# A change to a kernel

A Trainium2 kernel in Tile for eight cores. Each change is traced through the code before it is run; then its result is given, and at the end why.

## The reference

~~~python
import numpy as np
import jax
import jax.numpy as jnp
def _softmax(x, axis=-1):
    return jax.nn.softmax(x, axis=axis)
def _gelu(x):
    return jax.nn.gelu(x, approximate=True)
def _silu(x):
    return jax.nn.silu(x)
def _sigmoid(x):
    return jax.nn.sigmoid(x)
def _layernorm(x, axis=-1, eps=1e-05):
    m = jnp.mean(x, axis=axis, keepdims=True)
    v = jnp.var(x, axis=axis, keepdims=True)
    return (x - m) / jnp.sqrt(v + eps)
def _scatter_add(tgt, idx, src, axis=0):
    return tgt.at[idx].add(src)
def _segment_sum(src, seg, n):
    return jax.ops.segment_sum(src, seg, n)
kernel_name = 'mk_adj_resnorm_d2_adj_r2_282e44'
def setup_float32(seed: int=0):
    np.random.seed(seed)
    _w = jnp.asarray
    def _rec_inputs():
        import jax
        import jax.numpy as jnp
        _gk = jax.random.key(0)
        x = -0.0002928 + 1 * jax.random.normal(jax.random.fold_in(_gk, 1), (8, 1024, 128), jnp.float32)
        _a = jax.random.bernoulli(jax.random.fold_in(_gk, 2), 0.00390625, (1024, 1024))
        _a = jnp.logical_or(_a, jnp.swapaxes(_a, -1, -2))
        _a = jnp.logical_or(_a, jnp.eye(1024, dtype=bool))
        _af = _a.astype(jnp.float32)
        _af = _af * jax.random.uniform(jax.random.fold_in(_gk, 3), (1024, 1024), jnp.float32, 0.05, 1)
        adj = _af
        return (x, adj)
    x, adj = _rec_inputs()
    def _L0_gnn_setup():
        import jax, jax.numpy as jnp
        import numpy as np
        N = 2048
        NFEAT, NHID, NCLASS = (128, 256, 128)
        B = 4
        def _slconv(x, adj, S, W):
            support = jnp.einsum('bnf,fh->bnh', x, W)
            weighting = adj * S
            return jnp.einsum('nm,bmh->bnh', weighting, support)
        key = jax.random.key(0)
        ks = jax.random.split(key, 6)
        x = jax.random.normal(ks[0], (B, N, NFEAT), dtype=jnp.float32)
        adj = jax.random.uniform(ks[1], (N, N), dtype=jnp.float32)
        S = jnp.ones((N, N), dtype=jnp.float32)
        W1 = jax.random.normal(ks[2], (NFEAT, NHID), dtype=jnp.float32) / np.sqrt(NFEAT)
        W2 = jax.random.normal(ks[3], (NHID, 2 * NHID), dtype=jnp.float32) / np.sqrt(NHID)
        W3 = jax.random.normal(ks[4], (2 * NHID, NCLASS), dtype=jnp.float32) / np.sqrt(2 * NHID)
        return {'x': x, 'adj': adj, 'S': S, 'W1': W1, 'W2': W2, 'W3': W3}
    _L0_gnn_all = _L0_gnn_setup()
    _L0_gnn_in = {k: v for k, v in _L0_gnn_all.items() if k in ('W1', 'W2', 'W3')}
    del _L0_gnn_all
    def _L1_gnn_setup():
        import jax, jax.numpy as jnp
        import numpy as np
        B, T, D, H = (64, 1024, 128, 128)
        MAX_SKIP = 4
        def _lstm_last(Wih, Whh, bih, bhh, xs):
            N, _, Hd = xs.shape
            bias = bih + bhh
            def step(carry, x_t):
                h, c = carry
                g = x_t @ Wih.T + h @ Whh.T + bias
                i, f, gg, o = jnp.split(g, 4, axis=-1)
                c = jax.nn.sigmoid(f) * c + jax.nn.sigmoid(i) * jnp.tanh(gg)
                h = jax.nn.sigmoid(o) * jnp.tanh(c)
                return ((h, c), None)
            init = (jnp.zeros((N, Hd), xs.dtype), jnp.zeros((N, Hd), xs.dtype))
            (h_last, _), _ = jax.lax.scan(step, init, jnp.swapaxes(xs, 0, 1))
            return h_last
        key = jax.random.key(0)
        ks = jax.random.split(key, 8)
        s = 0.05
        x = jax.random.normal(ks[0], (B, T, D), jnp.float32)
        adj = jax.random.uniform(ks[1], (T, T), jnp.float32) / T
        Wg0 = jax.random.normal(ks[2], (D, H), jnp.float32) * s
        bg0 = jnp.zeros((H,), jnp.float32)
        Wg1 = jax.random.normal(ks[3], (H, H), jnp.float32) * s
        bg1 = jnp.zeros((H,), jnp.float32)
        Wih = jax.random.normal(ks[4], (MAX_SKIP, 4 * H, H), jnp.float32) * s
        Whh = jax.random.normal(ks[5], (MAX_SKIP, 4 * H, H), jnp.float32) * s
        bih = jax.random.normal(ks[6], (MAX_SKIP, 4 * H), jnp.float32) * s
        bhh = jax.random.normal(ks[7], (MAX_SKIP, 4 * H), jnp.float32) * s
        return dict(x=x, adj=adj, Wg0=Wg0, bg0=bg0, Wg1=Wg1, bg1=bg1, Wih=Wih, Whh=Whh, bih=bih, bhh=bhh)
    _L1_gnn_all = _L1_gnn_setup()
    _L1_gnn_in = {k: v for k, v in _L1_gnn_all.items() if k in ('Wg0', 'bg0', 'Wg1', 'bg1', 'Wih', 'Whh', 'bih', 'bhh')}
    del _L1_gnn_all
    return {'x': x, 'adj': adj, 'L0_gnn_W1': _L0_gnn_in['W1'], 'L0_gnn_W2': _L0_gnn_in['W2'], 'L0_gnn_W3': _L0_gnn_in['W3'], 'L1_gnn_Wg0': _L1_gnn_in['Wg0'], 'L1_gnn_bg0': _L1_gnn_in['bg0'], 'L1_gnn_Wg1': _L1_gnn_in['Wg1'], 'L1_gnn_bg1': _L1_gnn_in['bg1'], 'L1_gnn_Wih': _L1_gnn_in['Wih'], 'L1_gnn_Whh': _L1_gnn_in['Whh'], 'L1_gnn_bih': _L1_gnn_in['bih'], 'L1_gnn_bhh': _L1_gnn_in['bhh']}
def reference_float32(x, adj, L0_gnn_W1, L0_gnn_W2, L0_gnn_W3, L1_gnn_Wg0, L1_gnn_bg0, L1_gnn_Wg1, L1_gnn_bg1, L1_gnn_Wih, L1_gnn_Whh, L1_gnn_bih, L1_gnn_bhh):
    import jax
    import jax.numpy as jnp
    def _L0_gnn_ref(x, adj, S, W1, W2, W3):
        import jax, jax.numpy as jnp
        import numpy as np
        N = 2048
        NFEAT, NHID, NCLASS = (128, 256, 128)
        B = 4
        def _slconv(x, adj, S, W):
            support = jnp.einsum('bnf,fh->bnh', x, W)
            weighting = adj * S
            return jnp.einsum('nm,bmh->bnh', weighting, support)
        h = jax.nn.relu(_slconv(x, adj, S, W1))
        h = jax.nn.relu(_slconv(h, adj, S, W2))
        return _slconv(h, adj, S, W3)
    def _L1_gnn_ref(x, adj, Wg0, bg0, Wg1, bg1, Wih, Whh, bih, bhh):
        import jax, jax.numpy as jnp
        import numpy as np
        B, T, D, H = (64, 1024, 128, 128)
        MAX_SKIP = 4
        def _lstm_last(Wih, Whh, bih, bhh, xs):
            N, _, Hd = xs.shape
            bias = bih + bhh
            def step(carry, x_t):
                h, c = carry
                g = x_t @ Wih.T + h @ Whh.T + bias
                i, f, gg, o = jnp.split(g, 4, axis=-1)
                c = jax.nn.sigmoid(f) * c + jax.nn.sigmoid(i) * jnp.tanh(gg)
                h = jax.nn.sigmoid(o) * jnp.tanh(c)
                return ((h, c), None)
            init = (jnp.zeros((N, Hd), xs.dtype), jnp.zeros((N, Hd), xs.dtype))
            (h_last, _), _ = jax.lax.scan(step, init, jnp.swapaxes(xs, 0, 1))
            return h_last
        h = jax.nn.relu(jnp.einsum('ts,bsh->bth', adj, x @ Wg0 + bg0))
        h = jax.nn.relu(jnp.einsum('ts,bsh->bth', adj, h @ Wg1 + bg1))
        Bv, Tv, Hd = h.shape
        for p in range(1, MAX_SKIP + 1):
            nw = Tv // p
            wins = h[:, :nw * p, :].reshape(Bv * nw, p, Hd)
            last = _lstm_last(Wih[p - 1], Whh[p - 1], bih[p - 1], bhh[p - 1], wins)
            idx = jnp.arange(nw) * p + (p - 1)
            h = h.at[:, idx, :].set(last.reshape(Bv, nw, Hd))
        return h
    x = _layernorm(x + _L0_gnn_ref(x, adj, adj, L0_gnn_W1, L0_gnn_W2, L0_gnn_W3), axis=-1)
    x = _layernorm(x + _L1_gnn_ref(x, adj, L1_gnn_Wg0, L1_gnn_bg0, L1_gnn_Wg1, L1_gnn_bg1, L1_gnn_Wih, L1_gnn_Whh, L1_gnn_bih, L1_gnn_bhh), axis=-1)
    return x
_drawn_inputs = setup_float32
def setup_float32(seed=0):
    import zlib
    import numpy as np
    out = dict(_drawn_inputs(seed))
    spreads = {'L1_gnn_bg0': (0.0, 0.1), 'L1_gnn_bg1': (0.0, 0.487)}
    factors = {'L1_gnn_Whh': 8.0, 'L1_gnn_bih': 3.003, 'L1_gnn_bhh': 3.059}
    for name, (base, spread) in spreads.items():
        noise = np.random.default_rng([zlib.crc32(name.encode()), seed]).standard_normal(out[name].shape)
        drawn = base * np.exp(spread * noise) if base else spread * noise
        out[name] = jnp.asarray(drawn.astype(out[name].dtype))
    for name, factor in factors.items():
        out[name] = (out[name] * factor).astype(out[name].dtype)
    return out
def setup_inputs():
    return {k: jnp.asarray(v).astype(jnp.bfloat16) for k, v in setup_float32(0).items()}
def reference(**inputs):
    out = reference_float32(**{k: v.astype(jnp.float32) for k, v in inputs.items()})
    return jax.tree.map(lambda v: v.astype(jnp.bfloat16), out)
~~~

## The kernel

This version passes the check below.

~~~python
from contextlib import ExitStack
import concourse.bass as bass
import concourse.tile as tile
from concourse import mybir
from concourse.replica_groups import get_cc_xor_peer_info
ENG = mybir.EngineType
BF = mybir.dt.bfloat16
F32 = mybir.dt.float32
ACT = mybir.ActivationFunctionType
ALU = mybir.AluOpType
PSUM = bass.MemoryType.PSUM
P = 128
EPS = 1e-5
STREAMS = ((0, 384), (384, 768), (768, 1024))
GATES = (1, 0, 3, 2)
def input_shard_spec():
    return {"x": (("core_a", "core_b", "hbm"), None, None)}
def kernel(tc, ins, outs):
    nc = tc.nc
    out = outs[0]
    x, adj = ins["x"], ins["adj"]
    with (
        tc.tile_pool(name="const", bufs=1) as const,
        tc.tile_pool(name="work", bufs=2) as work,
        tc.tile_pool(name="cell", bufs=4) as cell,
    ):
        ones = const.tile([P, 512], BF, name="ones")
        nc.vector.memset(ones[:], 1.0)
        xs = const.tile([P, 8, P], BF, name="xs")
        for hf in range(2):
            nc.scalar.dma_start(
                out=xs[:, hf * 4:hf * 4 + 4, :], in_=x[0, hf * 512:hf * 512 + 512].rearrange("(t p) f -> p t f", p=P)
            )
        w1 = const.tile([P, 256], BF, name="w1")
        nc.scalar.dma_start(out=w1[:], in_=ins["L0_gnn_W1"][:, :])
        at = const.tile([P, 8, 1024], BF, name="at")
        wt = const.tile([P, 8, 1024], BF, name="wt")
        for nt in range(8):
            nc.sync.dma_start_transpose(
                out=at[:, :, nt * P:(nt + 1) * P], in_=adj[nt * P:(nt + 1) * P, :]
            )
        w2 = const.tile([P, 2, 512], BF, name="w2")
        nc.sync.dma_start(out=w2[:], in_=ins["L0_gnn_W2"].rearrange("(k p) h -> p k h", p=P))
        w3 = const.tile([P, 4, P], BF, name="w3")
        nc.sync.dma_start(out=w3[:], in_=ins["L0_gnn_W3"].rearrange("(k p) h -> p k h", p=P))
        wg = []
        for l in range(2):
            t = const.tile([P, P], BF, name=f"wg{l}")
            nc.sync.dma_start(out=t[:], in_=ins[f"L1_gnn_Wg{l}"][:, :])
            wg.append(t)
        bg0 = const.tile([P, P], BF, name="bg0")
        nc.sync.dma_start(out=bg0[:], in_=ins["L1_gnn_bg0"].rearrange("(o h) -> o h", o=1).to_broadcast([P, P]))
        bg1 = const.tile([P, P], BF, name="bg1")
        nc.gpsimd.memset(bg1[:], 0.0)
        nc.sync.dma_start(out=bg1[0:1, :], in_=ins["L1_gnn_bg1"].rearrange("(o h) -> o h", o=1))
        wihT = const.tile([P, 1, 2048], BF, name="wihT")
        whhT = const.tile([P, 1, 1536], BF, name="whhT")
        nc.sync.dma_start_transpose(out=wihT[:], in_=ins["L1_gnn_Wih"].rearrange("s g h -> (s g) h"))
        nc.sync.dma_start_transpose(out=whhT[:], in_=ins["L1_gnn_Whh"][1:4].rearrange("s g h -> (s g) h"))
        bias = const.tile([P, 2048], BF, name="bias")
        nc.gpsimd.memset(bias[:], 0.0)
        nc.sync.dma_start(out=bias[0:1, :], in_=ins["L1_gnn_bih"].rearrange("(o s) g -> o (s g)", o=1))
        nc.sync.dma_start(out=bias[1:2, :], in_=ins["L1_gnn_bhh"].rearrange("(o s) g -> o (s g)", o=1))
        mhalf = const.tile([P, 8], F32, name="mhalf")
        nc.vector.memset(mhalf[:], -0.5)
        frac = const.tile([P, 1], BF, name="frac")
        nc.vector.memset(frac[:], 1.0 / P)
        ident = const.tile([P, P], BF, name="ident")
        nc.gpsimd.memset(ident[:], 1.0)
        nc.gpsimd.affine_select(
            out=ident[:], in_=ident[:], pattern=[[-1, P]], base=0, channel_multiplier=1,
            compare_op=ALU.is_equal, fill=0.0,
        )
        warm = work.tile([P, 1], BF, name="warm")
        nc.scalar.activation(warm[:], ones[:, 0:1], ACT.Sigmoid)
        mine = [const.tile([P, 2 + (i < 2), P], BF, name=f"mine{i}") for i in range(3)]
        every = [const.tile([P, 8, 2 + (i < 2), P], BF, name=f"every{i}") for i in range(3)]
        for t in every:
            nc.gpsimd.memset(t[:].rearrange("p a b c -> p (a b c)"), 0.0)
        def centered(t, k, name):
            s = work.tile([P, k], F32, name="s" + name)
            for i in range(0, k, 2):
                nc.vector.tensor_reduce(
                    out=s[:, i:i + 2], in_=t[:, i:i + 2, :], axis=mybir.AxisListType.X, op=ALU.add, negate=True
                )
            nc.vector.tensor_scalar_mul(out=s[:], in0=s[:], scalar1=1.0 / P)
            c = const.tile([P, k, P], BF, name="c" + name)
            nc.gpsimd.tensor_tensor(
                out=c[:], in0=t[:], in1=s[:].rearrange("p (k o) -> p k o", o=1).to_broadcast([P, k, P]), op=ALU.add
            )
            return c
        x1 = const.tile([P, 8, P], BF, name="x1")
        yb = const.tile([P, 1024], BF, name="yb")
        sq = const.tile([P, 1024], BF, name="sq")
        u0 = const.tile([P, 8, P], BF, name="u0")
        rstd = const.tile([P, 8], F32, name="rstd")
        toss = const.tile([P, 2], F32, name="toss")
        h0T = const.tile([P, 1024], BF, name="h0T")
        u1 = const.tile([P, 8, P], BF, name="u1")
        x1T = const.tile([P, 1024], BF, name="x1T")
        epst = const.tile([P, 1], F32, name="epst")
        nc.vector.memset(epst[:], EPS)
        cmat = const.tile([P, P], BF, name="cmat")
        nc.gpsimd.tensor_scalar(out=cmat[:], in0=ident[:], scalar1=1.0 / P, scalar2=None, op0=ALU.subtract)
        H = const.tile([P, 1024], BF, name="H")
        last = const.tile([P, 256], BF, name="last")
        psum = ExitStack()
        banks = psum.enter_context(tc.tile_pool(name="banks", bufs=8, space=PSUM))
        if True:
            free = [banks.tile([P, 512], F32, name="bank") for _ in range(8)]
            a2p = [[free.pop(0) for nh in range(2)] for c in range(2)]
            def mm():
                free.append(free.pop(0))
                return free[-1]
            ps = mm()
            for i in range(8):
                nc.tensor.matmul(ps[:], lhsT=ones[:, :P], rhs=ones[:], start=True, stop=True)
            h1 = const.tile([P, 8, 256], BF, name="h1")
            def layer2(i):
                for nh in range(i // 4 + 1):
                    hi = min(i + 1, nh * 4 + 4)
                    for c in range(2):
                        nc.tensor.matmul(
                            a2p[c][nh][:, :hi * P - nh * 512], lhsT=h1[:, i, c * P:(c + 1) * P],
                            rhs=wt[:, i, nh * 512:hi * P], start=i == nh * 4, stop=i == 7, skip_group_check=True,
                        )
                    if nh == i // 4:
                        for mt in range(i):
                            for c in range(2):
                                nc.tensor.matmul(
                                    a2p[c][nh][:, i * P - nh * 512:(i + 1) * P - nh * 512],
                                    lhsT=h1[:, mt, c * P:(c + 1) * P], rhs=wt[:, mt, i * P:(i + 1) * P],
                                    start=False, stop=False, skip_group_check=True,
                                )
            manual = ExitStack()
            manual.enter_context(tc.manual_schedule(engines={ENG.PE, ENG.Activation, ENG.DVE, ENG.Pool}))
            a1s = [None] * 8
            def layer1(nt):
                ns = slice(nt * P, (nt + 1) * P)
                nc.vector.tensor_tensor(out=wt[:, :, ns], in0=at[:, :, ns], in1=at[:, :, ns], op=ALU.mult)
                ps = mm()
                for mt in range(8):
                    nc.tensor.matmul(ps[:, :P], lhsT=xs[:, mt, :], rhs=wt[:, mt, ns], start=mt == 0, stop=mt == 7)
                a1s[nt] = work.tile([P, P], BF, name="a1")
                nc.scalar.activation(a1s[nt][:], ps[:, :P], ACT.Copy)
            def expand1(nt):
                ps = mm()
                nc.tensor.matmul(ps[:, :256], lhsT=a1s[nt][:], rhs=w1[:], start=True, stop=True)
                nc.scalar.activation(h1[:, nt, :], ps[:, :256], ACT.Relu)
            for nt in range(8):
                layer1(nt)
                if nt:
                    expand1(nt - 1)
                if nt > 1:
                    layer2(nt - 2)
            expand1(7)
            layer2(6)
            layer2(7)
            xc = centered(xs, 8, "x")
            w3c = centered(w3, 4, "w")
            s3 = const.tile([P, 8, P], BF, name="s3")
            a2 = const.tile([P, 2, 1024], BF, name="a2")
            h2 = const.tile([P, 4, 1024], BF, name="h2")
            def evac_relu(eng, out, ps):
                if eng:
                    nc.vector.tensor_scalar_max(out=out, in0=ps, scalar1=0.0)
                else:
                    nc.scalar.activation(out, ps, ACT.Relu)
            def evac(eng, out, ps):
                if eng:
                    nc.vector.tensor_copy(out=out, in_=ps)
                else:
                    nc.scalar.activation(out, ps, ACT.Copy)
            def hidden(nh, hcs):
                ns = slice(nh * 512, nh * 512 + 512)
                for hc in hcs:
                    ps = mm()
                    for k in range(2):
                        nc.tensor.matmul(ps[:], lhsT=w2[:, k, hc * P:(hc + 1) * P], rhs=a2[:, k, ns], start=k == 0, stop=k == 1)
                    evac_relu(hc % 2, h2[:, hc, ns], ps[:])
            def support(nh):
                ps = mm()
                for q in range(4):
                    nt = nh * 4 + q
                    for k in range(4):
                        nc.tensor.matmul(
                            ps[:, q * P:(q + 1) * P], lhsT=h2[:, k, nt * P:(nt + 1) * P], rhs=w3c[:, k, :],
                            start=k == 0, stop=k == 3,
                        )
                evac(1 - nh, s3[:, nh * 4:nh * 4 + 4, :], ps[:].rearrange("p (a b) -> p a b", a=4))
            def aggregate(pt, lhs, w, lo, hi, mts, start=False):
                for mt in mts:
                    nc.tensor.matmul(
                        pt, lhsT=lhs[:, mt, :], rhs=w[:, mt, lo:hi], start=start and mt == 0, stop=mt == 7,
                        skip_group_check=True,
                    )
            for nh in range(2):
                for c in range(2):
                    evac(c, a2[:, c, nh * 512:nh * 512 + 512], a2p[c][nh][:])
            free += [t for pair in a2p for t in pair]
            hidden(0, range(4))
            hidden(1, range(4))
            support(0)
            support(1)
            nc.scalar.activation(toss[:, 0:1], s3[:, 4, 0:1], ACT.Sqrt, bias=epst[:], scale=0.0)
        yp = [None] * 4
        def third(nh, m0):
            for g in range(2):
                q = nh * 2 + g
                if m0 == 0:
                    yp[q] = mm()[:, :256]
                    for i in range(2):
                        nc.tensor.matmul(
                            yp[q][:, i * P:i * P + P], lhsT=xc[:, q * 2 + i, :], rhs=ident[:], start=i == 0, stop=False,
                            skip_group_check=True,
                        )
                aggregate(yp[q], s3, wt, q * 256, q * 256 + 256, range(m0, m0 + 4))
        def squares(q):
            nc.scalar.activation(sq[:, q * 256:q * 256 + 256], yp[q], ACT.Square)
        def plain(eng, q):
            evac(eng, yb[:, q * 256:q * 256 + 256], yp[q])
        def scale(nh):
            ts = slice(nh * 4, nh * 4 + 4)
            vp = mm()
            for q in range(4):
                lo = nh * 512 + q * P
                nc.tensor.matmul(vp[:, q:q + 1], lhsT=sq[:, lo:lo + P], rhs=frac[:], start=True, stop=True)
            nc.scalar.activation(rstd[:, ts], vp[:, :4], ACT.Sqrt, bias=epst[:])
            nc.vector.reciprocal(out=rstd[:, ts], in_=rstd[:, ts])
        def first_weights(nh):
            ps = mm()
            for q in range(4):
                lo = nh * 512 + q * P
                nc.tensor.matmul(ps[:, q * P:(q + 1) * P], lhsT=yb[:, lo:lo + P], rhs=wg[0][:], start=True, stop=True)
            for q in range(4):
                nt = nh * 4 + q
                nc.vector.scalar_tensor_tensor(
                    out=u0[:, nt, :], in0=ps[:, q * P:(q + 1) * P], scalar=rstd[:, nt:nt + 1], in1=bg0[:],
                    op0=ALU.mult, op1=ALU.add,
                )
        def residual_rows(nh):
            ts = slice(nh * 4, nh * 4 + 4)
            ps = mm()
            for q in range(4):
                lo = nh * 512 + q * P
                nc.tensor.matmul(ps[:, q * P:(q + 1) * P], lhsT=yb[:, lo:lo + P], rhs=ident[:], start=True, stop=True)
            if nh == 0:
                for q in range(4):
                    nc.scalar.activation(x1[:, q, :], ps[:, q * P:(q + 1) * P], ACT.Copy, scale=rstd[:, q:q + 1])
            else:
                nc.vector.tensor_tensor(
                    out=x1[:, ts, :], in0=ps[:].rearrange("p (a b) -> p a b", a=4),
                    in1=rstd[:, ts].rearrange("p (a o) -> p a o", o=1).to_broadcast([P, 4, P]), op=ALU.mult,
                )
        def residual_columns(nh):
            ps = mm()
            for q in range(4):
                nc.tensor.matmul(ps[:, q * P:(q + 1) * P], lhsT=x1[:, nh * 4 + q, :], rhs=ident[:], start=True, stop=True)
            nc.scalar.activation(x1T[:, nh * 512:nh * 512 + 512], ps[:], ACT.Copy)
        third(0, 0)
        third(0, 4)
        squares(0)
        plain(1, 1)
        squares(1)
        plain(1, 0)
        third(1, 0)
        scale(0)
        first_weights(0)
        third(1, 4)
        squares(2)
        squares(3)
        plain(0, 2)
        plain(1, 3)
        hp = [None] * 4
        def first(nh, m0, m1):
            for g in range(2):
                q = nh * 2 + g
                if m0 == 0:
                    hp[q] = mm()[:, :256]
                aggregate(hp[q], u0, at, q * 256, q * 256 + 256, range(m0, m1), start=m0 == 0)
        up = [None] * 4
        def second_bias(nh):
            for g in range(2):
                up[nh * 2 + g] = mm()
                for i in range(2):
                    nc.tensor.matmul(
                        up[nh * 2 + g][:, i * P:i * P + P], lhsT=ones[:, :P], rhs=bg1[:], start=i == 0, stop=False,
                        skip_group_check=True,
                    )
        def rectify(nh):
            for g in range(2):
                q = nh * 2 + g
                evac_relu(g, h0T[:, q * 256:q * 256 + 256], hp[q])
        def second_weights(nh):
            for g in range(2):
                q = nh * 2 + g
                for i in range(2):
                    nt = q * 2 + i
                    nc.tensor.matmul(
                        up[q][:, i * P:i * P + P], lhsT=h0T[:, nt * P:(nt + 1) * P], rhs=wg[1][:], start=False, stop=True,
                        skip_group_check=True,
                    )
                evac(g, u1[:, q * 2:q * 2 + 2, :], up[q][:, :256].rearrange("p (a b) -> p a b", a=2))
        first(0, 0, 4)
        scale(1)
        first_weights(1)
        nc.scalar.activation(toss[:, 1:2], rstd[:, 4:5], ACT.Sigmoid)
        first(1, 0, 4)
        first(0, 4, 8)
        rectify(0)
        second_bias(0)
        first(1, 4, 7)
        second_weights(0)
        first(1, 7, 8)
        rectify(1)
        second_bias(1)
        second_weights(1)
        sp = [None] * 3
        def second(i, m0):
            lo, hi = STREAMS[i]
            if m0 == 0:
                sp[i] = mm()
            aggregate(sp[i][:, :hi - lo], u1, at, lo, hi, range(m0, m0 + 4), start=m0 == 0)
            if m0:
                evac_relu(1, H[:, lo:hi], sp[i][:, :hi - lo])
        residual_rows(0)
        second(0, 0)
        residual_rows(1)
        second(1, 0)
        residual_columns(0)
        residual_columns(1)
        slots = [(1, 0, q * 256, 256, {}) for q in range(4)]
        for p in (2, 3, 4):
            parts = STREAMS if p > 2 else [(q * 256, q * 256 + 256) for q in range(4)]
            states = [{} for _ in parts]
            slots += [(p, t, lo // p, hi // p - lo // p, st) for t in range(p) for (lo, hi), st in zip(parts, states)]
        last_slot = len(slots) - 1
        gate = [None] * len(slots)
        tmp = [{} for _ in slots]
        def columns(i):
            p, t, w0, nw, _ = slots[i]
            return H[:, p * w0 + t:p * w0 + t + p * (nw - 1) + 1:p]
        def inputs(i):
            p, t, w0, nw, _ = slots[i]
            if p == 1:
                pair = [mm() for _ in range(2)]
                view = pair[0].rearrange("p (a b) -> p a b", a=2)
                gate[i] = ([None, view[:, 0, :], view[:, 1, :], pair[1][:, :256]], view, {1: 0, 2: 0, 3: 1})
            else:
                view = mm().rearrange("p (a b) -> p a b", a=4)[:, :, :nw]
                gate[i] = ([view[:, s, :] for s in range(4)], view[:, 0 if t else 1:3, :], {})
            started = set()
            for s in ((1, 2, 3) if t == 0 else (0, 1, 2, 3)):
                col = (p - 1) * 512 + GATES[s] * P
                b = gate[i][2].get(s, 0)
                nc.tensor.matmul(
                    gate[i][0][s], lhsT=bias[:, col:col + P], rhs=ones[:, :nw], start=b not in started, stop=False,
                    skip_group_check=True,
                )
                started.add(b)
                nc.tensor.matmul(
                    gate[i][0][s], lhsT=wihT[:, 0, col:col + P], rhs=columns(i), start=False, stop=t == 0,
                    skip_group_check=True,
                )
        def carried(i):
            p, t, w0, nw, st = slots[i]
            if t:
                for s in range(4):
                    col = (p - 2) * 512 + GATES[s] * P
                    nc.tensor.matmul(
                        gate[i][0][s], lhsT=whhT[:, 0, col:col + P], rhs=st["h"], start=False, stop=True,
                        skip_group_check=True,
                    )
        busy = free.pop(0)
        def filler(n):
            nc.tensor.matmul(busy[:, :n], lhsT=ident[:], rhs=ones[:, :n], start=True, stop=True)
        def gates(i):
            p, t, w0, nw, _ = slots[i]
            sg = tmp[i]["sg"] = cell.tile([P, 3, 256], BF, name="sg")
            gg = tmp[i]["gg"] = cell.tile([P, 256], BF, name="gg")
            nc.scalar.activation(sg[:, 0 if t else 1:3, :nw], gate[i][1], ACT.Sigmoid)
            nc.scalar.activation(gg[:, :nw], gate[i][0][3], ACT.Tanh)
        def products(i):
            p, t, w0, nw, st = slots[i]
            sg, gg = tmp[i]["sg"], tmp[i]["gg"]
            c = tmp[i]["c"] = cell.tile([P, 256], BF, name="c")
            if t:
                fc = tmp[i]["fc"] = cell.tile([P, 256], BF, name="fc")
                ig = tmp[i]["ig"] = cell.tile([P, 256], BF, name="ig")
                nc.vector.tensor_tensor(out=fc[:, :nw], in0=sg[:, 0, :nw], in1=st["c"], op=ALU.mult)
                nc.vector.tensor_tensor(out=ig[:, :nw], in0=sg[:, 1, :nw], in1=gg[:, :nw], op=ALU.mult)
            else:
                nc.vector.tensor_tensor(out=c[:, :nw], in0=sg[:, 1, :nw], in1=gg[:, :nw], op=ALU.mult)
            st["c"] = c[:, :nw]
        def total(i):
            p, t, w0, nw, st = slots[i]
            if t:
                fc, ig = tmp[i]["fc"], tmp[i]["ig"]
                nc.vector.tensor_tensor(out=tmp[i]["c"][:, :nw], in0=fc[:, :nw], in1=ig[:, :nw], op=ALU.add)
        def squash(i):
            nw = slots[i][3]
            tmp[i]["tc"] = cell.tile([P, 256], BF, name="tc_")
            nc.scalar.activation(tmp[i]["tc"][:, :nw], tmp[i]["c"][:, :nw], ACT.Tanh)
        def output(i):
            p, t, w0, nw, st = slots[i]
            if t < p - 1:
                h = cell.tile([P, 256], BF, name="h")
                st["h"] = dst = h[:, :nw]
            else:
                dst = last[:, w0:w0 + nw] if p == 4 else columns(i)
            nc.vector.tensor_tensor(out=dst, in0=tmp[i]["sg"][:, 2, :nw], in1=tmp[i]["tc"][:, :nw], op=ALU.mult)
        zs, fin, mvs = [None] * 2, [None] * 4, [None] * 4
        def quads(t, half):
            return t[:, half * 512:half * 512 + 512].rearrange("p (j q) -> p q j", q=4)
        def add_first(half):
            z = cell.tile([P, 2, 3, P], BF, name="z")
            zs[half] = z
            nc.gpsimd.tensor_tensor(out=z[:, 0], in0=quads(H, half)[:, 0:3, :], in1=quads(x1T, half)[:, 0:3, :], op=ALU.add)
        def square_first(half):
            z = zs[half]
            nc.gpsimd.tensor_tensor(out=z[:, 1], in0=z[:, 0], in1=z[:, 0], op=ALU.mult)
        def rows_first(half):
            z = zs[half]
            ps = fin[half] = mm().rearrange("p (a b) -> p a b", a=4)
            for r in range(3):
                nc.tensor.matmul(ps[:, r, :], lhsT=z[:, 0, r, :], rhs=cmat[:], start=True, stop=True)
            for r in range(3):
                for i in range(2):
                    nc.tensor.matmul(ps[:, 3, i * 4 + r:i * 4 + r + 1], lhsT=z[:, i, r, :], rhs=frac[:], start=True, stop=True)
        def variance_first(half):
            mv = mvs[half] = cell.tile([P, 4], F32, name="mv")
            ps = fin[half]
            nc.vector.tensor_copy(out=mv[:, :3], in_=ps[:, 3, 0:3])
            yield
            nc.vector.tensor_tensor(out=mv[:, :3], in0=mv[:, :3], in1=ps[:, 3, 0:3], op=ALU.mult)
            yield
            nc.vector.scalar_tensor_tensor(
                out=mv[:, :3], in0=ps[:, 3, 4:7], scalar=EPS, in1=mv[:, :3], op0=ALU.add, op1=ALU.subtract
            )
            yield
        def power(i, k):
            nc.gpsimd.tensor_tensor(out=mvs[i][:, :k], in0=mvs[i][:, :k], in1=mhalf[:, :k], op=ALU.pow)
        def scale_first(half, r):
            nc.vector.tensor_scalar_mul(out=mine[half][:, r, :], in0=fin[half][:, r, :], scalar1=mvs[half][:, r:r + 1])
        def rows_last(half):
            ps = fin[2 + half] = mm().rearrange("p (a b) -> p a b", a=4)
            nc.tensor.matmul(ps[:, 0, :], lhsT=quads(x1T, half)[:, 3, :], rhs=cmat[:], start=True, stop=False)
            nc.tensor.matmul(ps[:, 0, :], lhsT=last[:, half * P:half * P + P], rhs=cmat[:], start=False, stop=True)
        def variance_last(half):
            mvs[2 + half] = mv = cell.tile([P, 4], F32, name="mv")
            st = cell.tile([P, 6], F32, name="st")
            ag = cell.tile([P, 2], F32, name="ag")
            nc.vector.bn_stats(out=st[:], in_=fin[2 + half][:, 0, :])
            yield
            nc.vector.bn_aggr(out=ag[:], in_=st[:])
            yield
            nc.vector.tensor_scalar_add(out=mv[:, 0:1], in0=ag[:, 1:2], scalar1=EPS)
            yield
        def gather(i):
            def dst(rk, half):
                t = out[rk].rearrange("r (h j q) f -> h j r q f", h=2, q=4)
                return t[half, :, :, 3] if i == 2 else t[half, :, :, 0:3]
            own, rest = mine[i], every[i]
            parts = ((i, slice(0, 3)),) if i < 2 else ((0, 0), (1, 1))
            for half, sl in parts:
                nc.sync.dma_start(out=dst(slice(0, 1), half)[:, 0], in_=own[:, sl])
            for arm in tc.SwitchCoreId([ENG.Pool, ENG.SP]):
                rk = arm.logical % 8
                if rk == 0:
                    if i == 0:
                        cc.wait_entry_barrier(synchronizes=[t[:] for t in every])
                    cc.wait_inc(cc.sems[i], 80, acquire=[rest[:, 1:8]])
                    for half, sl in parts:
                        nc.sync.dma_start(out=dst(slice(1, 8), half), in_=rest[:, 1:8, sl])
                else:
                    peer = get_cc_xor_peer_info(arm.logical, rk, node_id_4=arm.node_id_4)
                    cc.remote_dma(
                        rest[:, rk], own[:], remote_sem=cc.sems[i], pid=peer.peer_pid,
                        routing_id=peer.peer_routing_id, dma_engine_mask=peer.peer_dma_mask,
                    )
        second(0, 4)
        second(1, 4)
        inputs(0)
        inputs(1)
        second(2, 0)
        second(2, 4)
        inputs(2)
        v = [variance_first(0), variance_first(1)]
        w = [variance_last(0), variance_last(1)]
        final = ExitStack()
        for i in range(len(slots)):
            carried(i)
            gates(i)
            products(i)
            vs = {25: v[0], 29: v[1]}.get(i)
            if i:
                squash(i - 1)
                if vs:
                    next(vs)
                output(i - 1)
                if vs:
                    next(vs)
            total(i)
            if vs:
                next(vs)
            for half, at_slots in enumerate(((27, 27, 28), (31, 31, 32))):
                for r, k in enumerate(at_slots):
                    if k == i:
                        scale_first(half, r)
            for j, dep in ((i + 1, True), (i + 2, False)):
                if 2 < j < len(slots) and (slots[j][1] == 0 and j > 3) == dep:
                    inputs(j)
                    if dep:
                        filler(256)
            if i == 20:
                cc = final.enter_context(
                    tc.collective(replica_groups=[list(range(8))], shared_outs=[t[:] for t in every], sems=3)
                )
                add_first(0)
                square_first(0)
            if i == 21:
                add_first(1)
            if i == 24:
                rows_first(0)
            if i == 25:
                power(0, 3)
                square_first(1)
            if i == 28:
                rows_first(1)
                gather(0)
            if i == 29:
                power(1, 3)
            if i == 32:
                rows_last(0)
        squash(last_slot)
        next(w[0])
        output(last_slot)
        rows_last(1)
        next(w[0])
        next(w[0])
        gather(1)
        power(2, 1)
        for _ in range(3):
            next(w[1])
        power(3, 1)
        nc.scalar.activation(mine[2][:, 0, :], fin[2][:, 0, :], ACT.Copy, scale=mvs[2][:, 0:1])
        nc.vector.tensor_scalar_mul(out=mine[2][:, 1, :], in0=fin[3][:, 0, :], scalar1=mvs[3][:, 0:1])
        gather(2)
        final.close()
        manual.close()
        psum.close()
~~~

## The check

Each version is built for the chip and then run in the instruction-level simulator with its race detector on. The run must end, and the outputs must be finite and agree with the reference within bounds. A version can fail by a data race, a semaphore race, a deadlock, NaN or inf, wrong values, a read of memory that it has not written, or a refusal by the build. The simulator fills memory that was never written with NaN and refuses most reads of bytes that still belong to an earlier tile. Tile gives a tile its slot at its first write; tiles of one tag take their slots in the order in which the code first writes them, while other ready work may be reordered; a deadlock over slots is found when the kernel is built.

## Change 1, to the kernel above

~~~diff
--- before.py
+++ after.py
@@ -73,10 +73,8 @@
         )
         warm = work.tile([P, 1], BF, name="warm")
         nc.scalar.activation(warm[:], ones[:, 0:1], ACT.Sigmoid)
-        mine = [const.tile([P, 2 + (i < 2), P], BF, name=f"mine{i}") for i in range(3)]
-        every = [const.tile([P, 8, 2 + (i < 2), P], BF, name=f"every{i}") for i in range(3)]
-        for t in every:
-            nc.gpsimd.memset(t[:].rearrange("p a b c -> p (a b c)"), 0.0)
+        mine = [const.tile([P, 3 if i < 2 else 1, P], BF, name=f"mine{i}") for i in range(4)]
+        every = [const.tile([P, 8, 3 if i < 2 else 1, P], BF, name=f"every{i}") for i in range(4)]
         def centered(t, k, name):
             s = work.tile([P, k], F32, name="s" + name)
             for i in range(0, k, 2):
@@ -112,6 +110,8 @@
             def mm():
                 free.append(free.pop(0))
                 return free[-1]
+            def take():
+                return free.pop(0)
             ps = mm()
             for i in range(8):
                 nc.tensor.matmul(ps[:], lhsT=ones[:, :P], rhs=ones[:], start=True, stop=True)
@@ -133,7 +133,7 @@
                                     start=False, stop=False, skip_group_check=True,
                                 )
             manual = ExitStack()
-            manual.enter_context(tc.manual_schedule(engines={ENG.PE, ENG.Activation, ENG.DVE, ENG.Pool}))
+            manual.enter_context(tc.manual_schedule(engines={ENG.PE, ENG.Activation, ENG.DVE, ENG.Pool, ENG.SP}))
             a1s = [None] * 8
             def layer1(nt):
                 ns = slice(nt * P, (nt + 1) * P)
@@ -240,23 +240,21 @@
                 )
         def residual_rows(nh):
             ts = slice(nh * 4, nh * 4 + 4)
-            ps = mm()
+            ps = take()
             for q in range(4):
                 lo = nh * 512 + q * P
                 nc.tensor.matmul(ps[:, q * P:(q + 1) * P], lhsT=yb[:, lo:lo + P], rhs=ident[:], start=True, stop=True)
-            if nh == 0:
-                for q in range(4):
-                    nc.scalar.activation(x1[:, q, :], ps[:, q * P:(q + 1) * P], ACT.Copy, scale=rstd[:, q:q + 1])
-            else:
-                nc.vector.tensor_tensor(
-                    out=x1[:, ts, :], in0=ps[:].rearrange("p (a b) -> p a b", a=4),
-                    in1=rstd[:, ts].rearrange("p (a o) -> p a o", o=1).to_broadcast([P, 4, P]), op=ALU.mult,
-                )
-        def residual_columns(nh):
-            ps = mm()
-            for q in range(4):
-                nc.tensor.matmul(ps[:, q * P:(q + 1) * P], lhsT=x1[:, nh * 4 + q, :], rhs=ident[:], start=True, stop=True)
-            nc.scalar.activation(x1T[:, nh * 512:nh * 512 + 512], ps[:], ACT.Copy)
+            nc.vector.tensor_tensor(
+                out=x1[:, ts, :], in0=ps[:].rearrange("p (a b) -> p a b", a=4),
+                in1=rstd[:, ts].rearrange("p (a o) -> p a o", o=1).to_broadcast([P, 4, P]), op=ALU.mult,
+            )
+            free.append(ps)
+        def residual_columns(q):
+            ps = take()
+            for i in range(2):
+                nc.tensor.matmul(ps[:, i * P:(i + 1) * P], lhsT=x1[:, q * 2 + i, :], rhs=ident[:], start=True, stop=True)
+            nc.vector.tensor_copy(out=x1T[:, q * 256:q * 256 + 256], in_=ps[:, :256])
+            free.append(ps)
         third(0, 0)
         third(0, 4)
         squares(0)
@@ -314,21 +312,18 @@
         first(1, 7, 8)
         rectify(1)
         second_bias(1)
-        second_weights(1)
         sp = [None] * 3
         def second(i, m0):
             lo, hi = STREAMS[i]
             if m0 == 0:
                 sp[i] = mm()
             aggregate(sp[i][:, :hi - lo], u1, at, lo, hi, range(m0, m0 + 4), start=m0 == 0)
-            if m0:
-                evac_relu(1, H[:, lo:hi], sp[i][:, :hi - lo])
-        residual_rows(0)
+        def settle(i, eng):
+            lo, hi = STREAMS[i]
+            evac_relu(eng, H[:, lo:hi], sp[i][:, :hi - lo])
         second(0, 0)
-        residual_rows(1)
+        second_weights(1)
         second(1, 0)
-        residual_columns(0)
-        residual_columns(1)
         slots = [(1, 0, q * 256, 256, {}) for q in range(4)]
         for p in (2, 3, 4):
             parts = STREAMS if p > 2 else [(q * 256, q * 256 + 256) for q in range(4)]
@@ -336,6 +331,7 @@
             slots += [(p, t, lo // p, hi // p - lo // p, st) for t in range(p) for (lo, hi), st in zip(parts, states)]
         last_slot = len(slots) - 1
         gate = [None] * len(slots)
+        held = [None] * len(slots)
         tmp = [{} for _ in slots]
         def columns(i):
             p, t, w0, nw, _ = slots[i]
@@ -343,11 +339,12 @@
         def inputs(i):
             p, t, w0, nw, _ = slots[i]
             if p == 1:
-                pair = [mm() for _ in range(2)]
+                held[i] = pair = [take() for _ in range(2)]
                 view = pair[0].rearrange("p (a b) -> p a b", a=2)
                 gate[i] = ([None, view[:, 0, :], view[:, 1, :], pair[1][:, :256]], view, {1: 0, 2: 0, 3: 1})
             else:
-                view = mm().rearrange("p (a b) -> p a b", a=4)[:, :, :nw]
+                held[i] = [take()]
+                view = held[i][0].rearrange("p (a b) -> p a b", a=4)[:, :, :nw]
                 gate[i] = ([view[:, s, :] for s in range(4)], view[:, 0 if t else 1:3, :], {})
             started = set()
             for s in ((1, 2, 3) if t == 0 else (0, 1, 2, 3)):
@@ -371,15 +368,13 @@
                         gate[i][0][s], lhsT=whhT[:, 0, col:col + P], rhs=st["h"], start=False, stop=True,
                         skip_group_check=True,
                     )
-        busy = free.pop(0)
-        def filler(n):
-            nc.tensor.matmul(busy[:, :n], lhsT=ident[:], rhs=ones[:, :n], start=True, stop=True)
         def gates(i):
             p, t, w0, nw, _ = slots[i]
             sg = tmp[i]["sg"] = cell.tile([P, 3, 256], BF, name="sg")
             gg = tmp[i]["gg"] = cell.tile([P, 256], BF, name="gg")
             nc.scalar.activation(sg[:, 0 if t else 1:3, :nw], gate[i][1], ACT.Sigmoid)
             nc.scalar.activation(gg[:, :nw], gate[i][0][3], ACT.Tanh)
+            free.extend(held[i])
         def products(i):
             p, t, w0, nw, st = slots[i]
             sg, gg = tmp[i]["sg"], tmp[i]["gg"]
@@ -421,7 +416,7 @@
             nc.gpsimd.tensor_tensor(out=z[:, 1], in0=z[:, 0], in1=z[:, 0], op=ALU.mult)
         def rows_first(half):
             z = zs[half]
-            ps = fin[half] = mm().rearrange("p (a b) -> p a b", a=4)
+            ps = fin[half] = take().rearrange("p (a b) -> p a b", a=4)
             for r in range(3):
                 nc.tensor.matmul(ps[:, r, :], lhsT=z[:, 0, r, :], rhs=cmat[:], start=True, stop=True)
             for r in range(3):
@@ -443,7 +438,7 @@
         def scale_first(half, r):
             nc.vector.tensor_scalar_mul(out=mine[half][:, r, :], in0=fin[half][:, r, :], scalar1=mvs[half][:, r:r + 1])
         def rows_last(half):
-            ps = fin[2 + half] = mm().rearrange("p (a b) -> p a b", a=4)
+            ps = fin[2 + half] = take().rearrange("p (a b) -> p a b", a=4)
             nc.tensor.matmul(ps[:, 0, :], lhsT=quads(x1T, half)[:, 3, :], rhs=cmat[:], start=True, stop=False)
             nc.tensor.matmul(ps[:, 0, :], lhsT=last[:, half * P:half * P + P], rhs=cmat[:], start=False, stop=True)
         def variance_last(half):
@@ -454,24 +449,28 @@
             yield
             nc.vector.bn_aggr(out=ag[:], in_=st[:])
             yield
-            nc.vector.tensor_scalar_add(out=mv[:, 0:1], in0=ag[:, 1:2], scalar1=EPS)
+            if half:
+                nc.scalar.activation(mv[:, 0:1], ag[:, 1:2], ACT.Sqrt, bias=epst[:])
+                nc.vector.reciprocal(out=mv[:, 0:1], in_=mv[:, 0:1])
+            else:
+                nc.vector.tensor_scalar_add(out=mv[:, 0:1], in0=ag[:, 1:2], scalar1=EPS)
             yield
+        def scale_last(half):
+            nc.vector.tensor_scalar_mul(out=mine[2 + half][:, 0, :], in0=fin[2 + half][:, 0, :], scalar1=mvs[2 + half][:, 0:1])
         def gather(i):
             def dst(rk, half):
                 t = out[rk].rearrange("r (h j q) f -> h j r q f", h=2, q=4)
-                return t[half, :, :, 3] if i == 2 else t[half, :, :, 0:3]
+                return t[half, :, :, 3:4] if i > 1 else t[half, :, :, 0:3]
             own, rest = mine[i], every[i]
-            parts = ((i, slice(0, 3)),) if i < 2 else ((0, 0), (1, 1))
-            for half, sl in parts:
-                nc.sync.dma_start(out=dst(slice(0, 1), half)[:, 0], in_=own[:, sl])
+            half = i % 2
+            nc.sync.dma_start(out=dst(slice(0, 1), half)[:, 0], in_=own[:])
             for arm in tc.SwitchCoreId([ENG.Pool, ENG.SP]):
                 rk = arm.logical % 8
                 if rk == 0:
                     if i == 0:
                         cc.wait_entry_barrier(synchronizes=[t[:] for t in every])
                     cc.wait_inc(cc.sems[i], 80, acquire=[rest[:, 1:8]])
-                    for half, sl in parts:
-                        nc.sync.dma_start(out=dst(slice(1, 8), half), in_=rest[:, 1:8, sl])
+                    nc.sync.dma_start(out=dst(slice(1, 8), half), in_=rest[:, 1:8])
                 else:
                     peer = get_cc_xor_peer_info(arm.logical, rk, node_id_4=arm.node_id_4)
                     cc.remote_dma(
@@ -479,20 +478,33 @@
                         routing_id=peer.peer_routing_id, dma_engine_mask=peer.peer_dma_mask,
                     )
         second(0, 4)
+        settle(0, 1)
         second(1, 4)
+        settle(1, 0)
         inputs(0)
         inputs(1)
         second(2, 0)
         second(2, 4)
-        inputs(2)
         v = [variance_first(0), variance_first(1)]
         w = [variance_last(0), variance_last(1)]
         final = ExitStack()
+        ahead = {0: [3], 3: [8], 4: [9], 5: [10], 6: [11], 11: [15], 12: [16], 13: [17], 14: [18], 15: [19], 16: [20],
+                 20: [24], 21: [25], 22: [26], 23: [27], 24: [28], 25: [29], 26: [30], 27: [31], 28: [32]}
+        behind = {1: [4], 2: [5], 3: [6], 4: [7], 10: [12], 11: [13], 12: [14], 19: [21], 20: [22], 21: [23]}
+        ready = set()
+        def carry(i):
+            if i < len(slots) and i not in ready:
+                ready.add(i)
+                carried(i)
         for i in range(len(slots)):
-            carried(i)
+            carry(i)
             gates(i)
             products(i)
-            vs = {25: v[0], 29: v[1]}.get(i)
+            if i == 0:
+                settle(2, 1)
+                free.extend(sp[2:])
+                inputs(2)
+            vs = {25: v[0], 28: v[1]}.get(i)
             if i:
                 squash(i - 1)
                 if vs:
@@ -503,49 +515,56 @@
             total(i)
             if vs:
                 next(vs)
-            for half, at_slots in enumerate(((27, 27, 28), (31, 31, 32))):
+            for half, at_slots in enumerate(((26, 27, 28), (30, 31, 32))):
                 for r, k in enumerate(at_slots):
                     if k == i:
                         scale_first(half, r)
-            for j, dep in ((i + 1, True), (i + 2, False)):
-                if 2 < j < len(slots) and (slots[j][1] == 0 and j > 3) == dep:
+            for j in ahead.get(i, ()):
+                inputs(j)
+            if i in behind:
+                carry(i + 1)
+                for j in behind[i]:
                     inputs(j)
-                    if dep:
-                        filler(256)
+            if i in (1, 2):
+                residual_rows(i - 1)
+            if 4 <= i < 8:
+                residual_columns(i - 4)
             if i == 20:
                 cc = final.enter_context(
-                    tc.collective(replica_groups=[list(range(8))], shared_outs=[t[:] for t in every], sems=3)
+                    tc.collective(replica_groups=[list(range(8))], shared_outs=[t[:] for t in every], sems=4)
                 )
                 add_first(0)
                 square_first(0)
             if i == 21:
                 add_first(1)
+                square_first(1)
             if i == 24:
                 rows_first(0)
             if i == 25:
                 power(0, 3)
-                square_first(1)
+            if i == 27:
+                rows_first(1)
             if i == 28:
-                rows_first(1)
                 gather(0)
-            if i == 29:
                 power(1, 3)
             if i == 32:
+                gather(1)
                 rows_last(0)
         squash(last_slot)
+        next(w[0])
         next(w[0])
         output(last_slot)
         rows_last(1)
         next(w[0])
-        next(w[0])
-        gather(1)
         power(2, 1)
-        for _ in range(3):
-            next(w[1])
-        power(3, 1)
-        nc.scalar.activation(mine[2][:, 0, :], fin[2][:, 0, :], ACT.Copy, scale=mvs[2][:, 0:1])
-        nc.vector.tensor_scalar_mul(out=mine[2][:, 1, :], in0=fin[3][:, 0, :], scalar1=mvs[3][:, 0:1])
+        nc.scalar.activation(toss[:, 0:1], toss[:, 1:2], ACT.Sqrt, bias=epst[:], scale=0.0)
+        next(w[1])
+        next(w[1])
+        scale_last(0)
         gather(2)
+        next(w[1])
+        scale_last(1)
+        gather(3)
         final.close()
         manual.close()
         psum.close()
~~~

### Trace

1. Hunks in order.
   - `mine`/`every` become four tiles each (3,3,1,1 rows), and the Pool memset of `every` goes.
   - `take()` pops a bank from `free` without returning it.
   - SP joins `manual_schedule`.
   - `residual_rows` and `residual_columns` use `take`/`append` and only DVE evacuates.
   - `second` loses its evacuation to `settle`, and `second_weights(1)` moves after `second(0, 0)`.
   - `inputs` takes banks into `held[i]`, and `gates(i)` gives them back. `busy`/`filler` go.
   - `rows_first`/`rows_last` use `take`.
   - `variance_last(1)` uses ScalarE Sqrt plus reciprocal, and `scale_last` is new.
   - `gather` runs for four indices with four semaphores.
   - The loop gets `ahead`, `behind`, `carry`, `settle(2, 1)` and `free.extend(sp[2:])`.

2. `every` without memset: who writes before the read? Core 0 reads `rest[:, 1:8]` after `cc.wait_inc(cc.sems[i], 80, acquire=[rest[:, 1:8]])`; the other arms write `rest[:, rk]` for rk 1 to 7 by `cc.remote_dma`. `rest[:, 0]` has no writer and no reader. How the builder counts the remote write as a tile's first write is not printed; `shared_outs` names all four tiles. The count 80 served both the three-row and two-row payloads before, so it does not follow the payload size. No fault is shown here.

3. SP in the manual schedule: can its order close a cycle? The SP instructions in the block are the gathers, in the order 0,1,2,3. Each `mine[i]` is fully written above its `gather(i)`: `scale_first` for half 0 at 26,27,28 with gather 0 at 28; half 1 at 30,31,32 with gather 1 at 32; `scale_last` before gathers 2 and 3. Senders do not wait on core 0's later Pool work in the printed lines. All edges point forward.

4. Slot map: 0-3 are p=1; 4-7 and 8-11 are p=2; 12-14, 15-17, 18-20 are p=3; 21-23, 24-26, 27-29, 30-32 are p=4. Is every `inputs` issued once? Before the loop 0,1; at i=0 slots 2,3; `behind` gives 4-7, 12-14, 21-23; `ahead` gives 8-11, 15-20, 24-32. That is 0 to 32 complete.

5. Does each `inputs` follow the H writes it needs? `output(0)` is in trip 1, and `inputs(4)` is after it in trip 1. Slot 12 (columns 0-383) needs outputs 8 and 9; `output(9)` is in trip 10, and `inputs(12)` is at its end. Slot 21 needs `output(18)`, trip 19, same trip. Slot 3 (columns 768-1023) needs `settle(2, 1)`, which comes earlier in trip 0. These hold. `carry(11)` at i=10 uses h of slot 7, output in trip 8; `carry(20)` at 19 uses h of slot 17, output in trip 18. Both are set.

6. Bank list, numbering the tiles 0-7. `a2p` takes 0-3, so `free=[4,5,6,7]`. One warm-up `mm()` gives [5,6,7,4]; sixteen layer-1 calls leave it unchanged. `free += ...` gives [5,6,7,4,0,1,2,3]. Eight `hidden` calls change nothing, and two `support` calls give [7,4,0,1,2,3,5,6].

7. Continuing: yp0=7, yp1=4, yp2=0, yp3=1; scale(0)=2, first_weights(0)=3; hp0=5, hp1=6; scale(1)=7, first_weights(1)=4; hp2=0, hp3=1; up0=2, up1=3; up2=5, up3=6. Each earlier holder has been read by then. `free=[7,4,0,1,2,3,5,6]`. Then sp0=7 and sp1=4, giving [0,1,2,3,5,6,7,4].

8. `inputs(0)` takes 0,1 and `inputs(1)` takes 2,3, leaving [5,6,7,4]. `second(2, 0)` runs `sp[i] = mm()`. `mm` is `free.append(free.pop(0))`, so sp2=5 and the list becomes [6,7,4,5]: bank 5 is in use and also listed.

9. Trip 0: `gates(0)` runs `free.extend(held[0])`, giving [6,7,4,5,0,1]. `settle(2, 1)` reads bank 5. Then `free.extend(sp[2:])` appends bank 5 although `mm` already put it there: [6,7,4,5,0,1,5]. Does the duplicate get handed out while its twin is live? `inputs(2)` takes 6,7. `ahead[0]` runs `inputs(3)`, which takes 4,5. Left: [0,1,5]. Slot 3 now keeps its fourth gate in `pair[1][:, :256]`, which is bank 5.

10. Trip 1: `gates(1)` returns 2,3, giving [0,1,5,2,3]; `inputs(4)` takes 0; `residual_rows(0)` takes 1 and appends it. List [5,2,3,1].

11. Trip 2: `gates(2)` returns 6,7 at the end. `behind[2]` runs `inputs(5)`, whose `held[i] = [take()]` pops bank 5. Slot 5 has p=2, t=0, nw=128, and writes s=1,2,3 at columns 128-511, the first matmul with start=True. Slot 3's `gates(3)` runs only in trip 3. So columns 128-255 of `pair[1]` now hold slot 5's s=1 preactivation (`GATES[1]` = 0, the input gate) where slot 3's tanh-gate preactivation was.

12. Does any line refuse or order this away? Both uses name the same bank tile, so Tile orders the PE writes and then the Tanh read by trace order: no race, no cycle. `skip_group_check=True` stands on these matmuls. By the Trainium skill's page on PSUM, a first matmul clears the bank's written-bits, not its data, and overwrites its own columns; the bytes read are therefore written and finite. `nc.scalar.activation(gg[:, :nw], gate[i][0][3], ACT.Tanh)` in trip 3 uses wrong values for 128 of slot 3's 256 columns.

13. Effect: `products(3)` and `output(3)` write `columns(3)`, H columns 768-1023; 896-1023 are wrong. Later passes take H as input, so an eighth of each core's rows carries a wrong cell candidate into the final layer norm. This is far beyond rounding.

14. Remaining places. `take` does not empty the list: in trips 20-28 at most about four slots are held plus `fin` banks. `variance_last` yields three times and gets three `next` calls per half. `rows_last(0)` at 32 needs `last[:, 0:128]`, written by outputs 30 and 31, traced by trip 32. The new ScalarE Sqrt on `[P,1]` F32 reads `epst`, which is written early.

15. Ranking: the duplicated bank 5 is fixed by the Python list and holds on every schedule. The unmemset `every` tiles are only an unseen-builder question. The forecast is a run that ends with finite but wrong values, first damaged when `inputs(5)` overwrites slot 3's gate.

Verdict before the run: it gives wrong values (chance of passing: 4 in 100).

### Result

The version gave wrong values.

~~~text
AssertionError: relative error 6.112150e-02 > 2e-2
assert 0.06112150219821157 < 0.02
~~~

## Trying a fix

Steps 8 to 11 found it: `free.extend(sp[2:])` lists bank 5 twice, and `inputs(5)` overwrites gate columns that slot 3 still needs. The relative error 6.112150e-02 against the bound 2e-2 is that finite damage. A repair must leave one entry per bank.

~~~diff
--- before.py
+++ after.py
@@ -503,5 +503,4 @@
             if i == 0:
                 settle(2, 1)
-                free.extend(sp[2:])
                 inputs(2)
             vs = {25: v[0], 28: v[1]}.get(i)
~~~

Bank 5 stays listed once, by `mm()`. Nothing is taken between `second(2, 0)` and `settle(2, 1)`. Slot 2 then gets 6,7 and slot 3 gets 4,5, leaving [0,1]; trips 1 and 2 hand out 0,1 and 2,3. The list is one entry shorter, yet later at most four gate banks and two `fin` banks are held together. A second numeric slip behind the first is the remaining risk; the `H`, `h` and `last` orders recount cleanly. Chance of passing: 90 in 100.

The patched version passed the check.

The pass confirms that the duplicate entry caused the failure; the patched version was not run on a chip. The patch cures it and gives up only the redundant give-back. The forecast's "at most four gate banks" is wrong: in trips 4 to 6 five are held, and `residual_columns` takes a sixth bank for a moment, still within eight. No other printed line gives a bank back twice.

## Why change 1 failed

Rule, from the code: a bank must not be handed out again while its holder is still to be read. With take and give-back, a second entry in `free` lets that happen, though not every use of it overlaps a live one. Before the change no `extend` followed this `mm()` line, and rotation kept no bank listed twice. A chip would be harmed too: the wrong operands are fixed by the instruction list, and the PSUM page says a first matmul overwrites and raises no error.

The trace in hindsight. The forecast was right. Steps 8 to 11 decided it, and their bank lists recount correctly through trip 2. Step 13 is loose in one point: `products(3)` writes the tile `c`, and only `output(3)` writes `columns(3)`.

The trace stops at the first overlap, but the duplicate survives. `inputs(21)` takes bank 5 in trip 19 and `inputs(22)` takes it in trip 20, before `gates(21)`. `inputs(29)` takes it in trip 25 and `inputs(30)` in trip 26; `carried(29)` then adds onto slot 30's sums. Step 13's "an eighth of each core's rows" covers only the first collision's share, and how much each overlap contributes was not run.

Steps 2 and 3 rested partly on unprinted behaviour of the builder. The patched version keeps the missing memset of `every` and the SP schedule and passes, which settles both doubts for the check.

To carry over. When a change replaces a rotating buffer list by explicit take and give-back, check that every buffer given back was really removed when taken, and follow any double entry to the end of the loop.
